# Keep the first twelve groups' normalised input and layer output in SBUF between the second and third phases, and scope setup buffers to the first phase

A Trainium2 kernel in raw Bass, reviewed for correctness before it was run.

## The reference

~~~python
import numpy as np
import jax
import jax.numpy as jnp
def _softmax(x, axis=-1):
    return jax.nn.softmax(x, axis=axis)
def _gelu(x):
    return jax.nn.gelu(x, approximate=True)
def _silu(x):
    return jax.nn.silu(x)
def _sigmoid(x):
    return jax.nn.sigmoid(x)
def _layernorm(x, axis=-1, eps=1e-05):
    m = jnp.mean(x, axis=axis, keepdims=True)
    v = jnp.var(x, axis=axis, keepdims=True)
    return (x - m) / jnp.sqrt(v + eps)
def _scatter_add(tgt, idx, src, axis=0):
    return tgt.at[idx].add(src)
def _segment_sum(src, seg, n):
    return jax.ops.segment_sum(src, seg, n)
kernel_name = 'mk_gnn_preln_d2_gnn_r64_19785d'
def setup_inputs(seed: int=0):
    np.random.seed(seed)
    _w = jnp.asarray
    def _rec_inputs():
        import jax
        import jax.numpy as jnp
        _gk = jax.random.key(seed)
        x = -0.0002117 + 1 * jax.random.normal(jax.random.fold_in(_gk, 1), (50000, 256), jnp.float32)
        src = jax.random.randint(jax.random.fold_in(_gk, 2), (12500,), 0, 50000, jnp.int32)
        dst = jnp.minimum((50000 * jax.random.uniform(jax.random.fold_in(_gk, 3), (12500,)) ** 2.0).astype(jnp.int32), 49999)
        _o = jnp.argsort(dst, stable=True)
        src = src[_o]
        dst = dst[_o]
        edge_attr_256 = -5.16925e-05 + 1.00005 * jax.random.normal(jax.random.fold_in(_gk, 13), (12500, 256), jnp.float32)
        return (x, src, dst, edge_attr_256)
    x, src, dst, edge_attr_256 = _rec_inputs()
    def _L0_gnn_setup():
        import jax, jax.numpy as jnp
        import numpy as np
        N_NODES = 100000
        N_EDGES = 6250
        C = 256
        NUM_GRAPHS = 64
        EPS = 1e-05
        key = jax.random.key(seed)
        ks = jax.random.split(key, 12)
        x = jax.random.normal(ks[0], (N_NODES, C), dtype=jnp.float32)
        edge_index = jax.random.randint(ks[1], (2, N_EDGES), 0, N_NODES, dtype=jnp.int32)
        edge_attr = jax.random.normal(ks[2], (N_EDGES, C), dtype=jnp.float32)
        batch = jnp.sort(jax.random.randint(ks[3], (N_NODES,), 0, NUM_GRAPHS, dtype=jnp.int32))
        s1 = 1.0 / np.sqrt(C)
        s2 = 1.0 / np.sqrt(2 * C)
        W1 = jax.random.normal(ks[4], (C, 2 * C), dtype=jnp.float32) * s1
        b1 = jnp.zeros((2 * C,), dtype=jnp.float32)
        bn_gamma = jnp.ones((2 * C,), dtype=jnp.float32)
        bn_beta = jnp.zeros((2 * C,), dtype=jnp.float32)
        W2 = jax.random.normal(ks[5], (2 * C, C), dtype=jnp.float32) * s2
        b2 = jnp.zeros((C,), dtype=jnp.float32)
        ln_w = jnp.ones((C,), dtype=jnp.float32)
        ln_b = jnp.zeros((C,), dtype=jnp.float32)
        gn_w = jnp.ones((C,), dtype=jnp.float32)
        gn_b = jnp.zeros((C,), dtype=jnp.float32)
        gn_ms = jnp.ones((C,), dtype=jnp.float32)
        return dict(x=x, edge_index=edge_index, edge_attr=edge_attr, batch=batch, W1=W1, b1=b1, bn_gamma=bn_gamma, bn_beta=bn_beta, W2=W2, b2=b2, ln_w=ln_w, ln_b=ln_b, gn_w=gn_w, gn_b=gn_b, gn_ms=gn_ms)
    _L0_gnn_all = _L0_gnn_setup()
    _L0_gnn_in = {k: v for k, v in _L0_gnn_all.items() if k in ('W1', 'b1', 'bn_gamma', 'bn_beta', 'W2', 'b2', 'ln_w', 'ln_b', 'gn_w', 'gn_b', 'gn_ms')}
    del _L0_gnn_all
    def _L1_gnn_setup():
        import jax, jax.numpy as jnp
        import numpy as np
        N_NODES = 10000
        N_EDGES = 5000
        D = 256
        key = jax.random.key(seed)
        k_x, k_w, k_m, k_s, k_d = jax.random.split(key, 5)
        x = jax.random.normal(k_x, (N_NODES, D), dtype=jnp.float32)
        W = jax.random.normal(k_w, (D, D), dtype=jnp.float32)
        M = jax.random.normal(k_m, (D, D), dtype=jnp.float32)
        edge_src = jax.random.randint(k_s, (N_EDGES,), 0, N_NODES, dtype=jnp.int64)
        edge_dst = jax.random.randint(k_d, (N_EDGES,), 0, N_NODES, dtype=jnp.int64)
        return {'x': x, 'W': W, 'M': M, 'edge_src': edge_src, 'edge_dst': edge_dst}
    _L1_gnn_all = _L1_gnn_setup()
    _L1_gnn_in = {k: v for k, v in _L1_gnn_all.items() if k in ('W', 'M')}
    del _L1_gnn_all
    return {'x': x, 'src': src, 'dst': dst, 'edge_attr_256': edge_attr_256, 'L0_gnn_W1': _L0_gnn_in['W1'], 'L0_gnn_b1': _L0_gnn_in['b1'], 'L0_gnn_bn_gamma': _L0_gnn_in['bn_gamma'], 'L0_gnn_bn_beta': _L0_gnn_in['bn_beta'], 'L0_gnn_W2': _L0_gnn_in['W2'], 'L0_gnn_b2': _L0_gnn_in['b2'], 'L0_gnn_ln_w': _L0_gnn_in['ln_w'], 'L0_gnn_ln_b': _L0_gnn_in['ln_b'], 'L0_gnn_gn_w': _L0_gnn_in['gn_w'], 'L0_gnn_gn_b': _L0_gnn_in['gn_b'], 'L0_gnn_gn_ms': _L0_gnn_in['gn_ms'], 'L1_gnn_W': _L1_gnn_in['W'], 'L1_gnn_M': _L1_gnn_in['M']}
def reference(x, src, dst, edge_attr_256, L0_gnn_W1, L0_gnn_b1, L0_gnn_bn_gamma, L0_gnn_bn_beta, L0_gnn_W2, L0_gnn_b2, L0_gnn_ln_w, L0_gnn_ln_b, L0_gnn_gn_w, L0_gnn_gn_b, L0_gnn_gn_ms, L1_gnn_W, L1_gnn_M):
    import jax
    import jax.numpy as jnp
    def _L0_gnn_ref(x, edge_index, edge_attr, batch, W1, b1, bn_gamma, bn_beta, W2, b2, ln_w, ln_b, gn_w, gn_b, gn_ms):
        import jax, jax.numpy as jnp
        import numpy as np
        N_NODES = 100000
        N_EDGES = 6250
        C = 256
        NUM_GRAPHS = 64
        EPS = 1e-05
        src, dst = (edge_index[0], edge_index[1])
        msg = jax.nn.relu(x[src] + edge_attr)
        agg = jnp.zeros_like(x).at[dst].add(msg)
        h = x + agg
        h = h @ W1 + b1
        mu = jnp.mean(h, axis=0)
        var = jnp.mean((h - mu) ** 2, axis=0)
        h = (h - mu) / jnp.sqrt(var + EPS) * bn_gamma + bn_beta
        h = jax.nn.relu(h) @ W2 + b2
        cnt = jax.ops.segment_sum(jnp.ones((h.shape[0],), h.dtype), batch, NUM_GRAPHS)
        denom = jnp.maximum(cnt, 1.0) * C
        mean_g = jax.ops.segment_sum(h.sum(axis=1), batch, NUM_GRAPHS) / denom
        h = h - mean_g[batch][:, None]
        var_g = jax.ops.segment_sum((h * h).sum(axis=1), batch, NUM_GRAPHS) / denom
        h = h * jax.lax.rsqrt(var_g + EPS)[batch][:, None] * ln_w + ln_b
        cnt_c = jnp.maximum(cnt, 1.0)[:, None]
        mean = jax.ops.segment_sum(h, batch, NUM_GRAPHS) / cnt_c
        out = h - mean[batch] * gn_ms
        var2 = jax.ops.segment_sum(out * out, batch, NUM_GRAPHS) / cnt_c
        out = out * jax.lax.rsqrt(var2 + EPS)[batch] * gn_w + gn_b
        out = jax.nn.relu(out)
        return x + out
    def _L1_gnn_ref(x, W, M, edge_src, edge_dst):
        import jax, jax.numpy as jnp
        import numpy as np
        N_NODES = 10000
        N_EDGES = 5000
        D = 256
        self_term = x @ W
        msg = x @ M
        agg = jax.ops.segment_sum(msg[edge_src], edge_dst, num_segments=x.shape[0])
        return jax.nn.relu(self_term + agg)
    edge_index = jnp.stack([src, dst])
    batch0 = jnp.zeros((50000,), jnp.int32)
    h = jnp.maximum(_layernorm(x, axis=-1), 0.0)
    x = x + _L0_gnn_ref(h, edge_index, edge_attr_256, batch0, L0_gnn_W1, L0_gnn_b1, L0_gnn_bn_gamma, L0_gnn_bn_beta, L0_gnn_W2, L0_gnn_b2, L0_gnn_ln_w, L0_gnn_ln_b, L0_gnn_gn_w, L0_gnn_gn_b, L0_gnn_gn_ms)
    h = jnp.maximum(_layernorm(x, axis=-1), 0.0)
    x = x + _L1_gnn_ref(h, L1_gnn_W, L1_gnn_M, src, dst)
    return x
_drawn_inputs = setup_inputs
def setup_inputs(seed=0):
    import zlib
    import numpy as np
    out = dict(_drawn_inputs(seed))
    spreads = {'L0_gnn_b1': (0.0, 2.0),
     'L0_gnn_bn_gamma': (1.0, 0.2),
     'L0_gnn_bn_beta': (0.0, 0.276),
     'L0_gnn_b2': (0.0, 0.573),
     'L0_gnn_ln_w': (1.0, 0.6),
     'L0_gnn_ln_b': (0.0, 0.767),
     'L0_gnn_gn_w': (1.0, 0.2),
     'L0_gnn_gn_b': (0.0, 0.1),
     'L0_gnn_gn_ms': (1.0, 0.2)}
    factors = {}
    for name, (base, spread) in spreads.items():
        noise = np.random.default_rng([zlib.crc32(name.encode()), seed]).standard_normal(out[name].shape)
        drawn = base * np.exp(spread * noise) if base else spread * noise
        out[name] = jnp.asarray(drawn.astype(out[name].dtype))
    for name, factor in factors.items():
        out[name] = (out[name] * factor).astype(out[name].dtype)
    return out
~~~

## The kernel before

This version passed the check below.

Parts that the change does not touch are left out, as marked.

~~~python
import concourse.bass as bass
from concourse import mybir
from contextlib import ExitStack
FP32 = mybir.dt.float32
FP32R = mybir.dt.float32r
I32 = mybir.dt.int32
ALU = mybir.AluOpType
ACT = mybir.ActivationFunctionType
NODES, CH, HID, EDGES = 50000, 256, 512, 12500
P = 128
T = 3
TILES = NODES // P
GROUPS = TILES // T
REST = NODES - P * TILES
NG = GROUPS + 1
GC = P * T
KC = CH // P
HC = HID // P
EP = P - 1
ET = -(-EDGES // EP)
EREST = EDGES - EP * (ET - 1)
ST = -(-EDGES // P)
SREST = EDGES - P * (ST - 1)
NO_ROW = 1 << 20
EPS = 1e-5
# ... lines 26 to 28 left out
def ring(at, size):
    k, u, r, n = at
    assert n % size == 0
    return u % size, r * (n // size) + u // size
def is_int(k):
    return isinstance(k, int)
def inside(at, n):
# ... lines 36 to 41 left out
def columns(k):
    p, n = group_shape(k)
    return p * n
def group_rows(table, k):
    if is_int(k) and k == GROUPS:
        return table[P * TILES:NODES, :].rearrange("(p t) c -> p t c", t=1)
    return table[0:P * TILES, :].rearrange("(p t) c -> p t c", t=TILES)[:, bass.ds(k * T, T), :]
def group_block(table, k):
    return table[k] if is_int(k) else table[bass.ds(k, 1)].rearrange("a p c n -> (a p) c n")
def rounds(eng, step, steps, unroll, peel, flush):
    def one_round(i):
        for u in range(unroll):
# ... lines 54 to 61 left out
GU, EU = 8, 6
AHEAD = 4
def mixed_rounds(eng, group, edge, group_flush, edge_flush):
# ... lines 65 to 78 left out
    for j in range(max(len(left), len(tiles))):
        for kind, k in left[j:j + 1] + tiles[j:j + 1]:
            if kind == "g":
                group((k, k % GU, k // GU, GU))
            else:
                edge((k, k % EU, k // EU, EU))
def gnn_kernel(nc, x, src, dst, edge_attr, W1, b1, bn_gamma, bn_beta, W2, b2, ln_w, ln_b,
               gn_w, gn_b, gn_ms, W, M, out):
    sum_table = nc.dram_tensor("sum_table", (ET * P, CH), FP32, kind="Internal").ap()
    index_table = nc.dram_tensor("index_table", (P, ET, 4), I32, kind="Internal").ap()
    id_table = nc.dram_tensor("id_table", (NODES, 1), I32, kind="Internal").ap()
    dst_table = nc.dram_tensor("dst_table", (ET * P,), I32, kind="Internal").ap()
    sorted_src = nc.dram_tensor("sorted_src", (ST * P, 1), I32, kind="Internal").ap()
    sorted_dst = nc.dram_tensor("sorted_dst", (ST * P, 1), I32, kind="Internal").ap()
    sorted_attr = nc.dram_tensor("sorted_attr", (ST * P, CH), FP32, kind="Internal").ap()
    xh_table = nc.dram_tensor("xh_table", (NODES, CH), FP32, kind="Internal").ap()
    x1_table = nc.dram_tensor("x1_table", (NODES, CH), FP32, kind="Internal").ap()
    yT_table = nc.dram_tensor("yT_table", (NG, P, KC, GC), FP32, kind="Internal").ap()
    with ExitStack() as ctx:
        def sb(name, shape, dt=FP32, scope=ctx):
            return scope.enter_context(nc.sbuf_tensor(name, shape, dt))
        phase = []
        def sem(name):
            phase.append(nc.alloc_semaphore(name))
# ... lines 103 to 105 left out
            nc.all_engine_barrier()
            phase.clear()
        bank = [ctx.enter_context(nc.psum_tensor(f"bank{i}", [P, 512], FP32)) for i in range(2)]
        pair = [ctx.enter_context(nc.psum_tensor(f"pair{i}", [P, 2, 512], FP32)) for i in range(3)]
        ident = sb("ident", [P, P])
        ones = sb("ones", [P, 1])
        but_first = sb("but_first", [P, 1])
        mean_of = sb("mean_of", [P, P])
        eps = sb("eps", [P, 1])
        zeros = sb("zeros", [P, 512])
        no_rows = sb("no_rows", [P, TILES], I32)
        W1s = sb("W1s", [P, KC, HID])
        W2s = sb("W2s", [P, HC, CH])
        W1h = sb("W1h", [P, KC, HID], FP32R)
        W1l = sb("W1l", [P, KC, HID], FP32R)
        W2h = sb("W2h", [P, HC, CH], FP32R)
        W2l = sb("W2l", [P, HC, CH], FP32R)
        Ws = sb("Ws", [P, KC, CH])
        Ms = sb("Ms", [P, KC, CH])
        vec_rows = sb("vec_rows", [24, P])
        vec = sb("vec", [P, 24])
        src_rows = sb("src_rows", [ET, P], I32)
        dst_rows = sb("dst_rows", [ET, P], I32)
        next_rows = sb("next_rows", [ET, P], I32)
        rows_f = sb("rows_f", [ET, 3, P])
        src_f = sb("src_f", [P, ET])
        dst_f = sb("dst_f", [P, ET])
        next_f = sb("next_f", [P, ET])
        last_of = sb("last_of", [P, ET])
        twice_last = sb("twice_last", [P, ET])
        once_last = sb("once_last", [P, ET])
        er_factor = sb("er_factor", [P, ET, 2])
        carry_key = sb("carry_key", [P, ET])
        own_key = sb("own_key", [P, ET])
        key_tmp = sb("key_tmp", [P, ET])
        real_edge = sb("real_edge", [P, ET])
        prev_last = sb("prev_last", [P, ET])
        edge_id = sb("edge_id", [P, ET], I32)
        unsorted = sb("unsorted", [1, 1], I32)
        index = sb("index", [P, ET, 4], I32)
        rstd = sb("rstd", [P, NG * T])
        nmr = sb("nmr", [P, NG * T])
        Dm = sb("Dm", [P, 512])
        sums = sb("sums", [P, 4])
        mh = sb("mh", [P, 2])
        msg_sum = sb("msg_sum", [P, CH])
        WT = sb("WT", [P, KC, HID])
        small = sb("small", [P, 16, 4])
        bnA = sb("bnA", [P, HC])
        bnC = sb("bnC", [P, HC])
        yst = sb("yst", [P, KC, NG, 6])
        ymv = sb("ymv", [P, KC, 2])
        gnP = sb("gnP", [P, KC])
        gnQ = sb("gnQ", [P, KC])
        b1v, gammav, betav = vec[:, 0:4], vec[:, 4:8], vec[:, 8:12]
# ... lines 161 to 163 left out
        SC = 8
        CW = ST * P // SC
# ... lines 166 to 225 left out
        ones_made = sem("ones_made")
        index_made = sem("index_made")
        summed = sem("summed")
        split_loaded = sem("split_loaded")
        split_done = sem("split_done")
        G, B = bank[0], bank[1]
        tot_ps = pair[0][:, 0, 0:CH]
        GH = 4
        with ExitStack() as scope, nc.Block() as block:
            falls = sb("falls", [ET, P + 1], scope=scope)
            any_fall = sb("any_fall", [1, 1], scope=scope)
            place = sb("place", [P, ST, 1], I32, scope=scope)
            edge_pairs = sb("edge_pairs", [P, ST, 2], I32, scope=scope)
            key = sb("key", [P, ST], scope=scope)
            edge_no = sb("edge_no", [P, SC, ST], scope=scope)
            counts = sb("counts", [P, SC, ST], scope=scope)
            chunk_i = sb("chunk_i", [P, CW], I32, scope=scope)
            keys = sb("keys", [P, CW], scope=scope)
            order_i = sb("order_i", [P, CW], I32, scope=scope)
            order_f = sb("order_f", [P, CW], scope=scope)
            apart = sb("apart", [P, CW], scope=scope)
            attr_tile = sb("attr_tile", [P, CH], scope=scope)
            place_tile = sb("place_tile", [P, 1], I32, scope=scope)
            pair_tile = sb("pair_tile", [P, 2], I32, scope=scope)
            xr = sb("xr", [P, GU, T, CH], scope=scope)
            hr = sb("hr", [P, GH, T, CH + 1], scope=scope)
            st6 = sb("st6", [P, GU, T, 6], scope=scope)
            mv = sb("mv", [P, GU, T, 2], scope=scope)
# ... lines 254 to 260 left out
            e_q = sb("e_q", [P, EU, CH], scope=scope)
            e_bc = sb("e_bc", [P, EU, P], I32, scope=scope)
            e_sel = sb("e_sel", [P, EU, P], scope=scope)
            idx = sb("idx", [P, EU, 4], I32, scope=scope)
            est6 = sb("est6", [P, EU, 2, 6], scope=scope)
            emv = sb("emv", [P, EU, 2, 2], scope=scope)
# ... lines 267 to 271 left out
            def _(sp):
                def group(at):
# ... lines 274 to 278 left out
                    after(sp, h_done, k - GU + 1)
                    sp.dma_start(xr[0:p, s, 0:n, :], group_rows(x, k)).then_inc(x_in[s], 16)
                def edge(at):
                    if inside(at, ET):
# ... lines 283 to 309 left out
                sp.dma_start(id_table[0:P * TILES, :].rearrange("(p t) a -> p (t a)", t=TILES),
                             no_rows[:]).then_inc(ids_clear, 16)
                sp.dma_start(id_table[P * TILES:NODES, :], no_rows[0:REST, 0:1]).then_inc(ids_clear, 16)
                sp.wait_ge(flag_made, 1)
                unsorted_sp = sp.value_load(unsorted[0:1, 0:1], min_val=0, max_val=1)
# ... lines 315 to 323 left out
                sp.wait_ge(rows_float, 1)
                sp.dma_start(dst_table.rearrange("(t p) -> t p", p=P), dst_rows[:]).then_inc(dst_out, 16)
                sp.wait_ge(dst_out, 16)
                sp.wait_ge(index_made, 1)
# ... lines 328 to 334 left out
            def _(pool):
                pool.memset(hr[:, :, :, CH:CH + 1], 1.0)
                pool.memset(msg_sum[:], 0.0).then_inc(summed, 1)
                pool.memset(e_ea[0:1, :, :], 0.0)
                pool.memset(but_first[:], 1.0).then_inc(ones_made, 1)
# ... lines 340 to 505 left out
            def _(dve):
# ... lines 507 to 605 left out
                dve.memset(next_rows[:], NO_ROW + 1)
                dve.memset(no_rows[:], NO_ROW).then_inc(pads, 1)
                dve.memset(ones[:], 1.0)
                dve.memset(mean_of[:], 1.0 / CH)
                dve.memset(eps[:], EPS)
                dve.memset(zeros[:], 0.0).then_inc(consts, 1)
                group((0, 0, 0, GU))
                dve.wait_ge(ones_made, 1)
# ... lines 614 to 658 left out
                dve.tensor_copy(dst_rows[:, 0:1], dst_rows[:, P - 1:P])
                dve.tensor_copy(next_rows[:, 0:1], dst_rows[:, P - 1:P]).then_inc(ends_made, 1)
                dve.wait_ge(ends_made, 1)
                dve.tensor_copy(rows_f[:, 0, :], src_rows[:])
                dve.tensor_copy(rows_f[:, 1, :], dst_rows[:])
                dve.tensor_copy(rows_f[:, 2, :], next_rows[:]).then_inc(rows_float, 1)
                group((2, 2, 0, GU))
                dve.wait_ge(turned, 1)
# ... lines 667 to 673 left out
                dve.tensor_copy(index[:, :, 1], dst_f[:])
                dve.tensor_tensor(last_of[:], dst_f[:], next_f[:], ALU.not_equal).then_inc(idx_chain, 1)
                dve.tensor_copy(carry_key[:], dst_f[:])
                dve.tensor_copy(own_key[:], dst_f[:]).then_inc(idx_chain, 1)
# ... lines 678 to 682 left out
                dve.wait_ge(idx_chain, 4)
                dve.tensor_tensor(key_tmp[:], key_tmp[:], dst_f[:], ALU.add).then_inc(idx_chain, 1)
                dve.wait_ge(idx_chain, 5)
                dve.tensor_copy(index[:, :, 2], key_tmp[:])
                dve.wait_ge(pool_consts, 1)
                dve.tensor_copy(index[:, :, 3], edge_id[:])
                dve.tensor_scalar(real_edge[:], dst_f[:], float(NODES), 2.0, ALU.is_lt, ALU.mult).then_inc(idx_chain, 1)
                dve.wait_ge(idx_chain, 6)
                dve.tensor_tensor(twice_last[:], last_of[:], real_edge[:], ALU.mult)
# ... lines 692 to 707 left out
            def _(pe):
# ... lines 709 to 748 left out
                for j in range(3):
                    pe.transpose(pair[1][:, 0, j * P:j * P + ET], rows_f[:, j, :], ident[0:ET, 0:ET])
                pe.matmul(pair[1][:, 1, 0:ET], rows_f[:, 1, P - 1:P].broadcast_to([ET, P]), ident[0:ET, 0:ET],
                          start=True, stop=True).then_inc(turned, 1)
                for k in range(AHEAD):
# ... lines 754 to 757 left out
                pe.wait_ge(summed, ET + 1)
                add(G[:, CH + 2 + P:CH + 3 + P], msg_sum[:, 0:P], but_first[:])
                add(G[:, CH + 3 + P:CH + 4 + P], msg_sum[:, P:CH], but_first[:])
                pe.matmul(G[:, :], zeros[:, 0:P], zeros[:, 0:512], start=False, stop=True, skip_group_check=True)
                pe.matmul(B[:, :], zeros[:, 0:P], zeros[:, 0:512], start=False, stop=True, skip_group_check=True)
        next_phase()
        c0 = sem("c0")
        d_copied = sem("d_copied")
        d_made = sem("d_made")
        t_made = sem("t_made")
        wt_made = sem("wt_made")
        q_made = sem("q_made")
        var_made = sem("var_made")
        sdev_made = sem("sdev_made")
        N = float(NODES)
        bn_ready = sem("bn_ready")
        NU = 4
        x2_in = [sem(f"x2_in{s}") for s in range(NU)]
        a2_in = [sem(f"a2_in{s}") for s in range(NU)]
        y_out = [sem(f"y_out{s}") for s in range(NU)]
        xh_out = [sem(f"xh_out{s}") for s in range(NU)]
        ids_in = sem("ids_in")
        ids_got = sem("ids_got")
        a2_clear = sem("a2_clear")
        h2n_done = sem("h2n_done")
        xh2_done = sem("xh2_done")
        h2_done = sem("h2_done")
# ... lines 785 to 792 left out
        y_kept = sem("y_kept")
        yst_done = sem("yst_done")
        hT_ps, z_ps, y_ps = pair[0], [pair[1][:, 0, :], pair[1][:, 1, :], pair[2][:, 0, :], pair[2][:, 1, :]], bank
        with ExitStack() as scope, nc.Block() as block:
            xr = sb("xr2", [P, NU, T, CH], scope=scope)
            ar = sb("ar2", [P, NU, T, CH], scope=scope)
            hr = sb("hr2", [P, NU, T, CH], scope=scope)
            tH = sb("tH", [P, 2, KC, GC], FP32R, scope=scope)
            tL = sb("tL", [P, 2, KC, GC], FP32R, scope=scope)
            r32 = sb("r32", [P, HC, GC], scope=scope)
            rH = sb("rH", [P, HC, GC], FP32R, scope=scope)
            rL = sb("rL", [P, HC, GC], FP32R, scope=scope)
            yr = sb("yr", [P, NU, KC, GC], scope=scope)
            ids = sb("ids", [P, TILES], I32, scope=scope)
            ids_rest = sb("ids_rest", [P, 1], I32, scope=scope)
            idx = sb("idx2", [P, NU, T], I32, scope=scope)
            @block.sync
            def _(sp):
                sp.dma_start(ids[:], id_table[0:P * TILES, :].rearrange("(p t) a -> p (t a)", t=TILES)
                             ).then_inc(ids_in, 16)
                sp.dma_start(ids_rest[0:REST, :], id_table[P * TILES:NODES, :]).then_inc(ids_in, 16)
                def step(at):
                    if inside(at, NG):
                        k = at[0]
                        s, used = ring(at, NU)
                        p, n = group_shape(k)
                        after(sp, xh_out[s], 16 * used)
                        sp.dma_start(xr[0:p, s, 0:n, :], group_rows(x, k)).then_inc(x2_in[s], 16)
                    three = back(at, 3)
                    if inside(three, NG):
                        k = three[0]
                        s, _ = ring(three, NU)
                        p, n = group_shape(k)
                        sp.wait_ge(xh2_done, k + 1)
                        sp.dma_start(group_rows(xh_table, k), xr[0:p, s, 0:n, :]).then_inc(xh_out[s], 16)
                    six = back(at, 6)
                    if inside(six, NG):
                        k = six[0]
                        s, _ = ring(six, NU)
                        n = columns(k)
                        sp.wait_ge(y_kept, k + 1)
                        sp.dma_start(group_block(yT_table, k)[:, :, 0:n], yr[:, s, :, 0:n]).then_inc(y_out[s], 16)
                rounds(sp, step, NG, NU, 2, 6)
                for s in range(NU):
                    sp.wait_ge(y_out[s], 16 * (-(-(NG - s) // NU)))
                    sp.wait_ge(xh_out[s], 16 * (-(-(NG - s) // NU)))
            @block.gpsimd
            def _(pool):
                pool.wait_ge(ids_in, 32)
                def step(at):
                    if inside(at, NG):
                        k = at[0]
                        s, _ = ring(at, NU)
                        p, n = group_shape(k)
                        after(pool, t2_made, k - NU + 1)
                        pool.nop(nofuse=True)
                        pool.memset(ar[0:p, s, 0:n, :], 0.0)
                        where = ids_rest[0:p, :] if is_int(k) and k == GROUPS else ids[:, bass.ds(k * T, T)]
                        pool.tensor_copy(idx[0:p, s, 0:n], where).then_inc(a2_clear, 1)
                        pool.wait_ge(a2_clear, k + 1)
# ... lines 853 to 856 left out
                                                    bounds_check=ET * P - 1, oob_is_err=False
                                                    ).then_inc(a2_in[s], 16)
                    two = back(at, 2)
                    if inside(two, NG):
                        k = two[0]
                        s, _ = ring(two, NU)
                        p, n = group_shape(k)
                        pool.wait_ge(h2n_done, k + 1)
                        pool.nop(nofuse=True)
                        pool.tensor_tensor(xr[0:p, s, 0:n, :], xr[0:p, s, 0:n, :], hr[0:p, s, 0:n, :],
                                           ALU.add).then_inc(xh2_done, 1)
                rounds(pool, step, NG, NU, 1, 2)
            @block.scalar
            def _(act):
                def norm(at):
                    if not inside(at, NG):
                        return []
                    k = at[0]
                    s, used = ring(at, NU)
                    p, n = group_shape(k)
                    def piece(j):
                        if j == 0:
                            act.wait_ge(x2_in[s], 16 * (used + 1))
                            after(act, h2_done, k - NU + 1)
                            after(act, xh2_done, k - NU + 1)
                        one = act.activation(hr[0:p, s, j, :], xr[0:p, s, j, :], ACT.Relu,
                                             bias=nmr[0:p, bass.ds(k * T + j, 1)],
                                             scale=rstd[0:p, bass.ds(k * T + j, 1)])
                        if j == n - 1:
                            one.then_inc(h2n_done, 1)
                    return [lambda j=j: piece(j) for j in range(n)]
                def hidden(at, m):
                    if not inside(at, NG):
                        return
                    k = at[0]
                    n = columns(k)
                    after(act, rl_kept, (k - 1) * HC + m + 1)
                    act.wait_ge(z_made, k * HC + m + 1)
                    act.activation(r32[:, m, 0:n], z_ps[m][:, 0:n], ACT.Relu, bias=bnC[:, m:m + 1],
                                   scale=bnA[:, m:m + 1]).then_inc(r_kept, 1)
                def keep_y(at):
                    if not inside(at, NG):
                        return
                    k = at[0]
                    s, used = ring(at, NU)
                    n = columns(k)
                    act.wait_ge(y_made, k + 1)
                    after(act, yst_done, k - NU + 1)
                    after(act, y_out[s], 16 * used)
                    for c in range(KC):
                        last = act.activation(yr[:, s, c, 0:n], y_ps[c][:, 0:n], ACT.Identity,
                                              bias=b2v[:, c:c + 1])
                    last.then_inc(y_kept, 1)
                def keep_high(at):
                    if not inside(at, NG):
                        return
                    k = at[0]
                    s, _ = ring(at, 2)
                    n = columns(k)
                    act.wait_ge(t2_made, k + 1)
# ... lines 917 to 930 left out
                act.activation(sums[:, 1:4], G[:, CH + 1 + P:CH + 4 + P], ACT.Copy,
                               scale=1.0 / N).then_inc(d_copied, 1)
                for k in range(2):
                    for piece in norm((k, k, 0, NU)):
                        piece()
                act.wait_ge(var_made, 1)
                act.activation(small[:, 4, :], small[:, 3, :], ACT.Sqrt, bias=eps[:]).then_inc(sdev_made, 1)
                keep_high((0, 0, 0, NU))
                act.wait_ge(bn_ready, 1)
                rounds(act, step, NG, NU, 1, 1)
            @block.vector
            def _(dve):
                def add(at):
                    if not inside(at, NG):
                        return
                    k = at[0]
                    s, used = ring(at, NU)
                    p, n = group_shape(k)
                    dve.wait_ge(h2n_done, k + 1)
                    dve.wait_ge(a2_in[s], 16 * T * used + 16 * n)
                    dve.tensor_tensor(ar[0:p, s, 0:n, :], ar[0:p, s, 0:n, :], hr[0:p, s, 0:n, :],
                                      ALU.add).then_inc(h2_done, 1)
                def keep_low(at):
                    if not inside(at, NG):
                        return
                    k = at[0]
# ... lines 957 to 963 left out
                def stats(at, c):
                    if not inside(at, NG):
                        return
                    k = at[0]
                    s, _ = ring(at, NU)
                    n = columns(k)
                    if c == 0:
                        dve.wait_ge(y_kept, k + 1)
                    one = dve.bn_stats(yst[:, c, bass.ds(k, 1), :].rearrange("p a b -> p (a b)"),
                                       yr[:, s, c, 0:n])
                    if c == KC - 1:
                        one.then_inc(yst_done, 1)
                def high(at, m):
                    if not inside(at, NG):
                        return
                    k = at[0]
                    n = columns(k)
                    dve.wait_ge(r_kept, k * HC + m + 1)
                    after(dve, y_made, k)
                    dve.tensor_copy(rH[:, m, 0:n], r32[:, m, 0:n]).then_inc(rh_kept, 1)
                def low(at, m):
                    if not inside(at, NG):
                        return
                    k = at[0]
# ... lines 988 to 1028 left out
                link(dve.tensor_tensor(small[:, 5, :], b1v, small[:, 5, :], ALU.subtract))
                dve.wait_ge(sdev_made, 1)
                link(dve.reciprocal(small[:, 6, :], small[:, 4, :]))
                link(dve.tensor_tensor(bnA[:], small[:, 6, :], gammav, ALU.mult))
                link(dve.tensor_tensor(small[:, 7, :], bnA[:], small[:, 5, :], ALU.mult))
                dve.tensor_tensor(bnC[:], small[:, 7, :], betav, ALU.add).then_inc(bn_ready, 1)
                add((0, 0, 0, NU))
                add((1, 1, 0, NU))
                keep_low((0, 0, 0, NU))
                rounds(dve, step, NG, NU, 1, 1)
            @block.tensor
            def _(pe):
                def turn(at):
                    if not inside(at, NG):
                        return
                    k = at[0]
                    s, _ = ring(at, NU)
                    p, n = group_shape(k)
                    pe.wait_ge(h2_done, k + 1)
# ... lines 1048 to 1053 left out
                def step(at):
                    if not inside(at, NG):
                        return
                    k = at[0]
# ... lines 1058 to 1109 left out
        RU = 8
        RL = 4
# ... lines 1112 to 1128 left out
        def tile_of(pr, j):
            return pr[:, j // 2, (j % 2) * CH:(j % 2 + 1) * CH]
        def flat(t, p, n):
            return t.rearrange("p a b -> p (a b)")[0:p, 0:n * CH]
        with ExitStack() as scope, nc.Block() as block:
            xhr = sb("xhr", [P, RL, T, CH], scope=scope)
            yr = sb("yr3", [P, RL, KC, GC], scope=scope)
            gr = sb("gr", [P, 2, KC, GC], scope=scope)
            x1r = sb("x1r", [P, RU, T, CH], scope=scope)
            h1r = sb("h1r", [P, 2, T, CH], scope=scope)
            h1T = sb("h1T", [P, 2, KC, GC], scope=scope)
            orr = sb("orr", [P, RL, T, CH], scope=scope)
            st6 = sb("st6_3", [P, RU, T, 6], scope=scope)
            mv = sb("mv_3", [P, RU, T, 2], scope=scope)
            sd = sb("sd_3", [P, RU, T], scope=scope)
            r3 = sb("r3", [P, RU, T], scope=scope)
            n3 = sb("n3", [P, RU, T], scope=scope)
            @block.sync
            def _(sp):
                def step(at):
                    if inside(at, NG):
                        k = at[0]
                        s, _ = ring(at, RL)
                        p, n = group_shape(k)
                        after(sp, x1_done, k - RL + 1)
                        sp.dma_start(xhr[0:p, s, 0:n, :], group_rows(xh_table, k)).then_inc(xh_in[s], 16)
                        c = columns(k)
                        after(sp, g_done, k - RL + 1)
                        sp.dma_start(yr[:, s, :, 0:c], group_block(yT_table, k)[:, :, 0:c]).then_inc(y_in[s], 16)
                    four = back(at, 4)
                    if inside(four, NG):
# ... lines 1160 to 1162 left out
                        sp.wait_ge(x1_done, k + 1)
                        sp.dma_start(group_rows(x1_table, k), x1r[0:p, s, 0:n, :]).then_inc(x1_out[s], 16)
                    late = back(at, 10)
                    if inside(late, NG):
                        k = late[0]
                        s, _ = ring(late, RL)
                        p, n = group_shape(k)
                        sp.wait_ge(o_done, k + 1)
                        sp.dma_start(group_rows(out, k), orr[0:p, s, 0:n, :]).then_inc(o_out[s], 16)
                rounds(sp, step, NG, RU, 2, 10)
                for s in range(RU):
                    sp.wait_ge(x1_out[s], 16 * (-(-(NG - s) // RU)))
                for s in range(RL):
                    sp.wait_ge(o_out[s], 16 * (-(-(NG - s) // RL)))
            @block.scalar
            def _(act):
                def step(at):
                    if inside(at, NG):
                        k = at[0]
                        s, used = ring(at, RL)
                        f, _ = ring(at, 2)
                        m = columns(k)
                        act.wait_ge(y_in[s], 16 * (used + 1))
                        after(act, gt_made, k - 1)
                        for c in range(KC):
                            last = act.activation(gr[:, f, c, 0:m], yr[:, s, c, 0:m], ACT.Relu,
                                                  bias=gnQ[:, c:c + 1], scale=gnP[:, c:c + 1])
                        last.then_inc(g_done, 1)
                    three = back(at, 3)
                    if inside(three, NG):
                        k = three[0]
                        s, _ = ring(three, RU)
                        p, n = group_shape(k)
                        act.wait_ge(var3_done, k + 1)
                        after(act, rc3_done, k - RU + 1)
                        act.activation(sd[0:p, s, 0:n], mv[0:p, s, 0:n, 1], ACT.Sqrt,
                                       bias=eps[0:p, :]).then_inc(sd3_done, 1)
                    six = back(at, 6)
                    if inside(six, NG):
                        k = six[0]
                        s, _ = ring(six, 2)
                        n = columns(k)
                        act.wait_ge(h1t_made, k + 1)
# ... lines 1206 to 1210 left out
                    if inside(four, NG):
# ... lines 1212 to 1217 left out
                        for j in range(n):
                            last = act.activation(h1r[0:p, f, j, :], x1r[0:p, s, j, :], ACT.Relu,
                                                  bias=n3[0:p, s, j:j + 1], scale=r3[0:p, s, j:j + 1])
                        last.then_inc(h1_done, 1)
# ... lines 1222 to 1225 left out
                act.wait_ge(gn_ready, 1)
                rounds(act, step, NG, RU, 2, 6)
            @block.vector
            def _(dve):
                def step(at):
                    one = back(at, 1)
                    if inside(one, NG):
                        k = one[0]
                        s, used = ring(one, RL)
                        b, bused = ring(one, RU)
                        p, n = group_shape(k)
                        dve.wait_ge(xh_in[s], 16 * (used + 1))
                        dve.wait_ge(gt_made, k + 1)
                        after(dve, x1_out[b], 16 * bused)
                        after(dve, h1_done, k - RU + 1)
                        after(dve, o_done, k - RU + 1)
                        dve.tensor_tensor(flat(x1r[:, b, :, :], p, n), flat(xhr[:, s, :, :], p, n),
                                          flat(pair[0][:, :, :], p, n), ALU.add).then_inc(x1_done, 1)
                    four = back(at, 4)
                    if inside(four, NG):
                        k = four[0]
                        s, _ = ring(four, RU)
                        p, n = group_shape(k)
                        dve.wait_ge(sd3_done, k + 1)
                        after(dve, h1_done, k - RU + 1)
                        dve.reciprocal(r3[0:p, s, 0:n], sd[0:p, s, 0:n]).then_inc(rc3_done, 1)
                    two = back(at, 2)
                    if inside(two, NG):
# ... lines 1254 to 1257 left out
                        for j in range(n):
                            last = dve.bn_stats(st6[0:p, s, j, :], x1r[0:p, s, j, :])
                        last.then_inc(st3_done, 1)
                    if inside(four, NG):
# ... lines 1262 to 1265 left out
                        dve.scalar_tensor_tensor(out=n3[0:p, s, 0:n], in0=mv[0:p, s, 0:n, 0], scalar=-1.0,
                                                 in1=r3[0:p, s, 0:n], op0=ALU.mult,
                                                 op1=ALU.mult).then_inc(nb3_done, 1)
                    three = back(at, 3)
                    if inside(three, NG):
                        k = three[0]
                        s, _ = ring(three, RU)
                        p, n = group_shape(k)
                        after(dve, sd3_done, k - RU + 1)
# ... lines 1275 to 1299 left out
                E, V = ymv[:, :, 0], ymv[:, :, 1]
# ... lines 1301 to 1329 left out
            def _(pe):
                def step(at):
# ... lines 1332 to 1343 left out
                    if inside(five, NG):
# ... lines 1345 to 1353 left out
                        last.then_inc(h1t_made, 1)
                    six = back(at, 6)
                    if inside(six, NG):
                        k = six[0]
                        s, _ = ring(six, 2)
                        p, n = group_shape(k)
                        pe.wait_ge(h1t_kept, k + 1)
# ... lines 1361 to 1367 left out
                for c in range(KC):
                    last = pe.matmul(mu, mean_of[:], ymv[:, c, 0:1], start=c == 0, stop=c == KC - 1)
                last.then_inc(mu_made, 1)
                pe.wait_ge(vg_in, 1)
                for c in range(KC):
                    last = pe.matmul(vg, mean_of[:], row[2][:, c:c + 1], start=c == 0, stop=c == KC - 1)
                last.then_inc(vg_made, 1)
                pe.wait_ge(v1_made, 1)
                rounds(pe, step, NG, RU, 2, 6)
        next_phase()
        XU = 14
        XH = 7
        idx4_in = [sem(f"idx4_in{s}") for s in range(XU)]
        sd4_in = [sem(f"sd4_in{s}") for s in range(XU)]
        bc4_in = [sem(f"bc4_in{s}") for s in range(XH)]
        o4_out = [sem(f"o4_out{s}") for s in range(XU)]
        st4_done = sem("st4_done")
        var4_done = sem("var4_done")
        sd4_done = sem("sd4_done")
# ... lines 1387 to 1395 left out
        o4_done = sem("o4_done")
        with ExitStack() as scope, nc.Block() as block:
            e_s = sb("f_s", [P, XU, CH], scope=scope)
            e_d = sb("f_d", [P, XU, CH], scope=scope)
# ... lines 1400 to 1403 left out
            e_sT = sb("f_sT", [P, XH, KC, P], scope=scope)
            e_bc = sb("f_bc", [P, XH, P], I32, scope=scope)
            e_sel = sb("f_sel", [P, XH, P], scope=scope)
            e_go = sb("f_go", [P, XH, P], scope=scope)
            idx = sb("f_idx", [P, XU, 4], I32, scope=scope)
            est6 = sb("f_st6", [P, XU, 2, 6], scope=scope)
            emv = sb("f_mv", [P, XU, 2, 2], scope=scope)
# ... lines 1411 to 1587 left out
_INS = ['x', 'src', 'dst', 'edge_attr_256', 'L0_gnn_W1', 'L0_gnn_b1', 'L0_gnn_bn_gamma', 'L0_gnn_bn_beta',
        'L0_gnn_W2', 'L0_gnn_b2', 'L0_gnn_ln_w', 'L0_gnn_ln_b', 'L0_gnn_gn_w', 'L0_gnn_gn_b', 'L0_gnn_gn_ms',
        'L1_gnn_W', 'L1_gnn_M']
def kernel(**inputs):
# ... lines 1592 to 1597 left out
    for name in _INS:
        a = _np.ascontiguousarray(inputs[name])
        arrays[f"in_{name}"] = a
        args.append(nc.dram_tensor(f"in_{name}", a.shape, _mybir.dt.from_np(a.dtype), kind="ExternalInput").ap())
    out = nc.dram_tensor("out", (NODES, CH), _mybir.dt.float32, kind="ExternalOutput").ap()
# ... lines 1603 to 1606 left out
~~~

## The change

The second phase stores each group's `xh` and `yT` blocks to DRAM, and the third phase loads them back. This version keeps the first `KEPT = 12` groups of both in the SBUF tensors `xh_kept` and `y_stays`, so their stores and reloads disappear. Buffers needed only in the first phase move into that phase's scope to make room. The second phase peels `NPEEL = 5` rounds on SP, Pool, ACT and DVE so that every kept group has a Python integer index there, and the waits on store and load counts are reduced by the kept share.

~~~diff
--- before.py
+++ after.py
@@ -111,10 +111,8 @@
         ones = sb("ones", [P, 1])
         but_first = sb("but_first", [P, 1])
         mean_of = sb("mean_of", [P, P])
         eps = sb("eps", [P, 1])
-        zeros = sb("zeros", [P, 512])
-        no_rows = sb("no_rows", [P, TILES], I32)
         W1s = sb("W1s", [P, KC, HID])
         W2s = sb("W2s", [P, HC, CH])
         W1h = sb("W1h", [P, KC, HID], FP32R)
         W1l = sb("W1l", [P, KC, HID], FP32R)
@@ -123,23 +121,14 @@
         Ws = sb("Ws", [P, KC, CH])
         Ms = sb("Ms", [P, KC, CH])
         vec_rows = sb("vec_rows", [24, P])
         vec = sb("vec", [P, 24])
-        src_rows = sb("src_rows", [ET, P], I32)
-        dst_rows = sb("dst_rows", [ET, P], I32)
-        next_rows = sb("next_rows", [ET, P], I32)
-        rows_f = sb("rows_f", [ET, 3, P])
-        src_f = sb("src_f", [P, ET])
         dst_f = sb("dst_f", [P, ET])
-        next_f = sb("next_f", [P, ET])
         last_of = sb("last_of", [P, ET])
         twice_last = sb("twice_last", [P, ET])
         once_last = sb("once_last", [P, ET])
-        er_factor = sb("er_factor", [P, ET, 2])
         carry_key = sb("carry_key", [P, ET])
         own_key = sb("own_key", [P, ET])
-        key_tmp = sb("key_tmp", [P, ET])
-        real_edge = sb("real_edge", [P, ET])
         prev_last = sb("prev_last", [P, ET])
         edge_id = sb("edge_id", [P, ET], I32)
         unsorted = sb("unsorted", [1, 1], I32)
         index = sb("index", [P, ET, 4], I32)
@@ -147,9 +136,8 @@
         nmr = sb("nmr", [P, NG * T])
         Dm = sb("Dm", [P, 512])
         sums = sb("sums", [P, 4])
         mh = sb("mh", [P, 2])
-        msg_sum = sb("msg_sum", [P, CH])
         WT = sb("WT", [P, KC, HID])
         small = sb("small", [P, 16, 4])
         bnA = sb("bnA", [P, HC])
         bnC = sb("bnC", [P, HC])
@@ -231,8 +219,20 @@
         G, B = bank[0], bank[1]
         tot_ps = pair[0][:, 0, 0:CH]
         GH = 4
         with ExitStack() as scope, nc.Block() as block:
+            zeros = sb("zeros", [P, 512], scope=scope)
+            no_rows = sb("no_rows", [P, TILES], I32, scope=scope)
+            src_rows = sb("src_rows", [ET, P], I32, scope=scope)
+            dst_rows = sb("dst_rows", [ET, P], I32, scope=scope)
+            next_rows = sb("next_rows", [ET, P], I32, scope=scope)
+            rows_f = sb("rows_f", [ET, 3, P], scope=scope)
+            src_f = sb("src_f", [P, ET], scope=scope)
+            next_f = sb("next_f", [P, ET], scope=scope)
+            er_factor = sb("er_factor", [P, ET, 2], scope=scope)
+            msg_sum = sb("msg_sum", [P, CH], scope=scope)
+            key_tmp = sb("key_tmp", [P, ET], scope=scope)
+            real_edge = sb("real_edge", [P, ET], scope=scope)
             falls = sb("falls", [ET, P + 1], scope=scope)
             any_fall = sb("any_fall", [1, 1], scope=scope)
             place = sb("place", [P, ST, 1], I32, scope=scope)
             edge_pairs = sb("edge_pairs", [P, ST, 2], I32, scope=scope)
@@ -771,8 +771,15 @@
         sdev_made = sem("sdev_made")
         N = float(NODES)
         bn_ready = sem("bn_ready")
         NU = 4
+        KEPT = 3 * NU
+        NPEEL = KEPT // NU + 2
+        kept = ctx.enter_context(ExitStack())
+        xh_kept = sb("xh_kept", [P, KEPT, T, CH], scope=kept)
+        y_stays = sb("y_stays", [P, KEPT, KC, GC], scope=kept)
+        def stays(k):
+            return is_int(k) and k < KEPT
         x2_in = [sem(f"x2_in{s}") for s in range(NU)]
         a2_in = [sem(f"a2_in{s}") for s in range(NU)]
         y_out = [sem(f"y_out{s}") for s in range(NU)]
         xh_out = [sem(f"xh_out{s}") for s in range(NU)]
@@ -805,8 +812,12 @@
             yr = sb("yr", [P, NU, KC, GC], scope=scope)
             ids = sb("ids", [P, TILES], I32, scope=scope)
             ids_rest = sb("ids_rest", [P, 1], I32, scope=scope)
             idx = sb("idx2", [P, NU, T], I32, scope=scope)
+            def xbuf(k, s):
+                return xh_kept[:, k, :, :] if stays(k) else xr[:, s, :, :]
+            def ybuf(k, s):
+                return y_stays[:, k, :, :] if stays(k) else yr[:, s, :, :]
             @block.sync
             def _(sp):
                 sp.dma_start(ids[:], id_table[0:P * TILES, :].rearrange("(p t) a -> p (t a)", t=TILES)
                              ).then_inc(ids_in, 16)
@@ -815,28 +826,30 @@
                     if inside(at, NG):
                         k = at[0]
                         s, used = ring(at, NU)
                         p, n = group_shape(k)
-                        after(sp, xh_out[s], 16 * used)
-                        sp.dma_start(xr[0:p, s, 0:n, :], group_rows(x, k)).then_inc(x2_in[s], 16)
+                        if not stays(k):
+                            after(sp, xh_out[s], 16 * (used - KEPT // NU))
+                        sp.dma_start(xbuf(k, s)[0:p, 0:n, :], group_rows(x, k)).then_inc(x2_in[s], 16)
                     three = back(at, 3)
-                    if inside(three, NG):
+                    if inside(three, NG) and not stays(three[0]):
                         k = three[0]
                         s, _ = ring(three, NU)
                         p, n = group_shape(k)
                         sp.wait_ge(xh2_done, k + 1)
                         sp.dma_start(group_rows(xh_table, k), xr[0:p, s, 0:n, :]).then_inc(xh_out[s], 16)
                     six = back(at, 6)
-                    if inside(six, NG):
+                    if inside(six, NG) and not stays(six[0]):
                         k = six[0]
                         s, _ = ring(six, NU)
                         n = columns(k)
                         sp.wait_ge(y_kept, k + 1)
                         sp.dma_start(group_block(yT_table, k)[:, :, 0:n], yr[:, s, :, 0:n]).then_inc(y_out[s], 16)
-                rounds(sp, step, NG, NU, 2, 6)
+                rounds(sp, step, NG, NU, NPEEL, 6)
                 for s in range(NU):
-                    sp.wait_ge(y_out[s], 16 * (-(-(NG - s) // NU)))
-                    sp.wait_ge(xh_out[s], 16 * (-(-(NG - s) // NU)))
+                    stored = -(-(NG - s) // NU) - KEPT // NU
+                    sp.wait_ge(y_out[s], 16 * stored)
+                    sp.wait_ge(xh_out[s], 16 * stored)
             @block.gpsimd
             def _(pool):
                 pool.wait_ge(ids_in, 32)
                 def step(at):
@@ -862,11 +875,11 @@
                         s, _ = ring(two, NU)
                         p, n = group_shape(k)
                         pool.wait_ge(h2n_done, k + 1)
                         pool.nop(nofuse=True)
-                        pool.tensor_tensor(xr[0:p, s, 0:n, :], xr[0:p, s, 0:n, :], hr[0:p, s, 0:n, :],
+                        pool.tensor_tensor(xbuf(k, s)[0:p, 0:n, :], xbuf(k, s)[0:p, 0:n, :], hr[0:p, s, 0:n, :],
                                            ALU.add).then_inc(xh2_done, 1)
-                rounds(pool, step, NG, NU, 1, 2)
+                rounds(pool, step, NG, NU, NPEEL, 2)
             @block.scalar
             def _(act):
                 def norm(at):
                     if not inside(at, NG):
@@ -878,9 +891,9 @@
                         if j == 0:
                             act.wait_ge(x2_in[s], 16 * (used + 1))
                             after(act, h2_done, k - NU + 1)
                             after(act, xh2_done, k - NU + 1)
-                        one = act.activation(hr[0:p, s, j, :], xr[0:p, s, j, :], ACT.Relu,
+                        one = act.activation(hr[0:p, s, j, :], xbuf(k, s)[0:p, j, :], ACT.Relu,
                                              bias=nmr[0:p, bass.ds(k * T + j, 1)],
                                              scale=rstd[0:p, bass.ds(k * T + j, 1)])
                         if j == n - 1:
                             one.then_inc(h2n_done, 1)
@@ -900,12 +913,13 @@
                     k = at[0]
                     s, used = ring(at, NU)
                     n = columns(k)
                     act.wait_ge(y_made, k + 1)
-                    after(act, yst_done, k - NU + 1)
-                    after(act, y_out[s], 16 * used)
+                    if not stays(k):
+                        after(act, yst_done, k - NU + 1)
+                        after(act, y_out[s], 16 * (used - KEPT // NU))
                     for c in range(KC):
-                        last = act.activation(yr[:, s, c, 0:n], y_ps[c][:, 0:n], ACT.Identity,
+                        last = act.activation(ybuf(k, s)[:, c, 0:n], y_ps[c][:, 0:n], ACT.Identity,
                                               bias=b2v[:, c:c + 1])
                     last.then_inc(y_kept, 1)
                 def keep_high(at):
                     if not inside(at, NG):
@@ -936,9 +950,9 @@
                 act.wait_ge(var_made, 1)
                 act.activation(small[:, 4, :], small[:, 3, :], ACT.Sqrt, bias=eps[:]).then_inc(sdev_made, 1)
                 keep_high((0, 0, 0, NU))
                 act.wait_ge(bn_ready, 1)
-                rounds(act, step, NG, NU, 1, 1)
+                rounds(act, step, NG, NU, NPEEL, 1)
             @block.vector
             def _(dve):
                 def add(at):
                     if not inside(at, NG):
@@ -969,9 +983,9 @@
                     n = columns(k)
                     if c == 0:
                         dve.wait_ge(y_kept, k + 1)
                     one = dve.bn_stats(yst[:, c, bass.ds(k, 1), :].rearrange("p a b -> p (a b)"),
-                                       yr[:, s, c, 0:n])
+                                       ybuf(k, s)[:, c, 0:n])
                     if c == KC - 1:
                         one.then_inc(yst_done, 1)
                 def high(at, m):
                     if not inside(at, NG):
@@ -1034,9 +1048,9 @@
                 dve.tensor_tensor(bnC[:], small[:, 7, :], betav, ALU.add).then_inc(bn_ready, 1)
                 add((0, 0, 0, NU))
                 add((1, 1, 0, NU))
                 keep_low((0, 0, 0, NU))
-                rounds(dve, step, NG, NU, 1, 1)
+                rounds(dve, step, NG, NU, NPEEL, 1)
             @block.tensor
             def _(pe):
                 def turn(at):
                     if not inside(at, NG):
@@ -1145,9 +1159,9 @@
             n3 = sb("n3", [P, RU, T], scope=scope)
             @block.sync
             def _(sp):
                 def step(at):
-                    if inside(at, NG):
+                    if inside(at, NG) and not stays(at[0]):
                         k = at[0]
                         s, _ = ring(at, RL)
                         p, n = group_shape(k)
                         after(sp, x1_done, k - RL + 1)
@@ -1181,12 +1195,14 @@
                         k = at[0]
                         s, used = ring(at, RL)
                         f, _ = ring(at, 2)
                         m = columns(k)
-                        act.wait_ge(y_in[s], 16 * (used + 1))
+                        if not stays(k):
+                            act.wait_ge(y_in[s], 16 * (used + 1 - KEPT // RL))
+                        y = y_stays[:, k, :, :] if stays(k) else yr[:, s, :, :]
                         after(act, gt_made, k - 1)
                         for c in range(KC):
-                            last = act.activation(gr[:, f, c, 0:m], yr[:, s, c, 0:m], ACT.Relu,
+                            last = act.activation(gr[:, f, c, 0:m], y[:, c, 0:m], ACT.Relu,
                                                   bias=gnQ[:, c:c + 1], scale=gnP[:, c:c + 1])
                         last.then_inc(g_done, 1)
                     three = back(at, 3)
                     if inside(three, NG):
@@ -1233,14 +1249,16 @@
                         k = one[0]
                         s, used = ring(one, RL)
                         b, bused = ring(one, RU)
                         p, n = group_shape(k)
-                        dve.wait_ge(xh_in[s], 16 * (used + 1))
+                        if not stays(k):
+                            dve.wait_ge(xh_in[s], 16 * (used + 1 - KEPT // RL))
+                        xh = xh_kept[:, k, :, :] if stays(k) else xhr[:, s, :, :]
                         dve.wait_ge(gt_made, k + 1)
                         after(dve, x1_out[b], 16 * bused)
                         after(dve, h1_done, k - RU + 1)
                         after(dve, o_done, k - RU + 1)
-                        dve.tensor_tensor(flat(x1r[:, b, :, :], p, n), flat(xhr[:, s, :, :], p, n),
+                        dve.tensor_tensor(flat(x1r[:, b, :, :], p, n), flat(xh, p, n),
                                           flat(pair[0][:, :, :], p, n), ALU.add).then_inc(x1_done, 1)
                     four = back(at, 4)
                     if inside(four, NG):
                         k = four[0]
@@ -1373,8 +1391,9 @@
                     last = pe.matmul(vg, mean_of[:], row[2][:, c:c + 1], start=c == 0, stop=c == KC - 1)
                 last.then_inc(vg_made, 1)
                 pe.wait_ge(v1_made, 1)
                 rounds(pe, step, NG, RU, 2, 6)
+        kept.close()
         next_phase()
         XU = 14
         XH = 7
         idx4_in = [sem(f"idx4_in{s}") for s in range(XU)]
~~~

## The check

The check is the build for the chip, then a run in the instruction-level simulator with its race detector on. The run must end, and the outputs must be finite and agree with the reference within bounds. The ways it can end:

A. it passes
B. a data race: two accesses to the same memory (SBUF, PSUM or DRAM) that nothing orders, a PSUM bank conflict among them
C. a semaphore race: a wait that different increments can meet, or an increment or clear that is not ordered with a wait and can change what the wait sees
D. deadlock or hang: instructions wait on each other for ever, whether the build finds the cycle, the simulator stops, or the run times out
E. NaN or inf turns up in an output or on the way
F. wrong values: finite, but they differ from the reference by more than the check allows
G. a read of memory that was never written or still holds another tile's data, or an access out of bounds
H. the build refuses the kernel: no space, an operand or instruction that the hardware rules do not allow, or a check of the builder such as low-precision accumulation
I. the chip stops the program with an error

## The review, before the run

**Least trusted: `x2_in[s]` in the second phase.** There are only four of these semaphores, one for each `s = k % 4`. Before the change, `after(sp, xh_out[s], 16 * used)` held load k until the store of k-4 had landed. That store followed `xh2_done`, `h2n_done` and ACT's own wait on `x2_in[s]`. At most one load per semaphore was therefore outstanding.

Now the wait sits under `if not stays(k)`, and the store branches are skipped for kept groups. Tracing SP:
- k = 0 to 11 have no wait at all.
- k = 12 to 15 compute `16 * (3 - 3) = 0`, so `after` has nothing to wait for.
- The first real wait is `sp.wait_ge(xh2_done, k + 1)` in the `three` branch of step 15, after load 15 is issued.

The loads of groups 0, 4, 8 and 12 all add 16 to `x2_in[0]` with nothing between them. Slots 1 to 3 behave alike.

ACT still runs `act.wait_ge(x2_in[s], 16 * (used + 1))`. For group 0 it waits for 16, which parts of load 0 and load 4 can make up together. For group 4 it waits for 32 while loads 8 and 12 are also in flight.

The destinations in `xh_kept` are distinct, so no bytes are overwritten, but the count no longer names one load. Issue on the same SP queue does not repair this. The Trainium skill's "DMA: Bandwidth & Descriptors" page says that completions are not FIFO per issuing engine, and that two in-flight DMAs on one semaphore can satisfy the earlier wait too soon. Everywhere else visible, the kernel keeps one load set per semaphore in flight (`x_in[s]`, `a2_in[s]`, `xh_in[s]`). A race detector should object to the wait itself. The cure is a semaphore per kept group, or ordering load k after the wait for k-4.

**Checked and found sound:**
- **Space.** Persistent tensors take about 51.0 KB per partition, the kept pair 73.7 KB and the second phase 81.5 KB. That is about 206.2 KB against about 212,800 bytes usable. The third phase is similar. Without the scope moves the total would be about 216 KB.
- **Lifetime.** `kept` opens after the first scope closes and closes after the third, in stack order. The phase barrier separates the moved buffers from their reuse. Visible uses of `zeros`, `no_rows`, `msg_sum` and the row buffers are all in the first phase. `er_factor` cannot be seen in use, so a small doubt remains.
- **Peeling.** Register indices start at k = 20 in the second phase on the engines that use `stays`. The deepest look-back is 6, giving 14, which is at least 12, so `stays` returning False is right. The third phase peels 16 where visible. DVE's look-back of 1 gives 15, although DVE's own `rounds` call is not shown.
- **Store counts.** `stored` is 30 for slot 0 (groups 12 to 128) and 29 for slot 3 (15 to 127), matching the stores issued. Group 16 waits for 16 on `xh_out[0]`, which is the store of group 12.
- **`keep_y`.** Kept groups write fresh `y_stays` blocks. Group 12 is the first writer of `yr` slot 0, and group 16 waits for one store.
- **In-place add on Pool.** It follows `h2n_done`, hence ACT's read.
- **Third phase.** Group 12 waits for `16 * (3 + 1 - 3) = 16`, the first load on its semaphore. Later loads are held by `x1_done` and `g_done`, so one is in flight per slot. Skipped groups are never read from DRAM.
- **Deadlock.** The change removes waits or lowers their targets in step with the removed increments.
- **Shapes and numerics.** `xh_kept[:, k]` and `y_stays[:, k]` have the same layout as the ring slots, and the arithmetic is unchanged.

Chances: A 17%, B 7%, C 66%, D 1%, E 1%, F 1%, G 3%, H 4%, I 0%.

Forecast: C.

## The result

The version failed with a semaphore race.

~~~text
SemaphoreRace: Activation (I-5251) waits for semaphore $109 x2_in0 >= 16, which can be met by SP (I-4524) (incremented it to 16) and also by SP (I-4528) (incremented it to 32): on hardware the wait may pass after either.
~~~

## The repair

A later version passed the same check. Against the failing version:

~~~diff
--- before.py
+++ after.py
@@ -821,19 +821,21 @@
             def _(sp):
                 sp.dma_start(ids[:], id_table[0:P * TILES, :].rearrange("(p t) a -> p (t a)", t=TILES)
                              ).then_inc(ids_in, 16)
                 sp.dma_start(ids_rest[0:REST, :], id_table[P * TILES:NODES, :]).then_inc(ids_in, 16)
                 def step(at):
                     if inside(at, NG):
                         k = at[0]
                         s, used = ring(at, NU)
                         p, n = group_shape(k)
-                        if not stays(k):
+                        if is_int(k) and k < KEPT + NU:
+                            after(sp, h2n_done, k - NU + 1)
+                        else:
                             after(sp, xh_out[s], 16 * (used - KEPT // NU))
                         sp.dma_start(xbuf(k, s)[0:p, 0:n, :], group_rows(x, k)).then_inc(x2_in[s], 16)
                     three = back(at, 3)
                     if inside(three, NG) and not stays(three[0]):
                         k = three[0]
                         s, _ = ring(three, NU)
                         p, n = group_shape(k)
                         sp.wait_ge(xh2_done, k + 1)
                         sp.dma_start(group_rows(xh_table, k), xr[0:p, s, 0:n, :]).then_inc(xh_out[s], 16)
~~~

## Why

**The fault.** In the second phase, SP's load of group k adds 16 to `x2_in[s]`, with `s` = k mod 4. ACT's `norm` waits for that load with `act.wait_ge(x2_in[s], 16 * (used + 1))`. The count identifies load k if load k+4 cannot add to the same semaphore before ACT has passed this wait.

Before the change, `after(sp, xh_out[s], 16 * used)` ensured that. Load k+4 waited for the store of group k. That store came after `xh2_done`, which came after `h2n_done`, which ACT raised after its wait. The line protected the ring slot and kept the semaphore's steps apart.

The change gave the kept groups their own blocks, so the slot no longer needed protection. The wait moved under `if not stays(k)`, and the semaphore lost its protection too. Groups 0 to 11 load with no wait. Groups 12 to 15 call `after` with 16 * (3 - 3) = 0. The store branches of the early steps are skipped as well.

**The message.** SP's steps 0 to 4 now each emit only a load: the `three` and `six` branches either look back before group 0 or find a kept group. Load 4 is therefore the fourth instruction after load 0, and the two named SP instructions, I-4524 and I-4528, are four apart. The counts agree: load 0 brings `x2_in0` to 16 and load 4 brings it to 32. ACT's wait for 16 is the one for group 0. With both loads in flight, either can satisfy it.

By the same arithmetic the waits for groups 4 and 8 on this semaphore, and those on the other three, are exposed too. The tool printed only this one.

**The repair.** For integer k below `KEPT + NU` = 16, SP now executes `after(sp, h2n_done, k - NU + 1)`. A count of k - 3 on `h2n_done` means groups 0 to k-4 are normalised. ACT's wait for group k-4 precedes the activation that makes this increment. So load k adds to `x2_in[s]` only after the earlier wait on it has passed, and only load k can raise the count from 16 * used to 16 * (used + 1). For k below 4 the target is at most 0, and no earlier load shares the semaphore.

The bound 16, not 12, matters. Groups 12 to 15 are not kept, but their `xh_out` target is 0. With a bound of 12, load 12 could still overlap ACT's wait for group 8.

From group 16 on, the `else` branch is the failing version's line. Group 16 waits for 16 on `xh_out[0]`, the store of group 12, which again follows ACT's wait.

This is a cure: it restores a real order between the wait and the next increment. The cost is that SP runs at most four loads ahead of ACT. Nothing else differs, so the scope moves, the peeling, the reduced store and load counts (apart from the `xh_out` target of 0 for groups 12 to 15) and the third phase needed no repair. They pass the check as written.

A separate semaphore for each kept group would also give each wait a single meaning; not run. The evidence does not show whether more reports would have followed the first.

## On a chip

Yes, it could do harm: the skill's DMA page says that when two DMAs in flight share a semaphore, early engine completions of the second can fill the count for the first, and it reports stale data seen that way on trn2. Here ACT could read part of `xh_kept` for group 0 before its load had landed. This rests on that page and the code; no chip run of this kernel is shown.

## The review in hindsight

The review named the fault, the semaphore and the letter. The deciding step was to ask what else the removed wait had done: "At most one load per semaphore was therefore outstanding." It then traced SP with numbers, including groups 12 to 15, where `16 * (3 - 3) = 0` waits for nothing although those groups are not kept. That is the range the repair has to cover with `k < KEPT + NU`.

It also separated the two hazards, "so no bytes are overwritten, but the count no longer names one load", which decided between a data race and a semaphore race. Of its two cures, "ordering load k after the wait for k-4" is what the repair does through `h2n_done`. The places it called sound on space, store counts, peeling and the third phase were left as they were by the repair, and that version passed.

## What to carry to other kernels

When a change gives data its own buffer and drops the wait that guarded the old slot, check what else that wait ordered. If loads that are waited for one by one still share a semaphore, check that each is held until its issuer or the consumer has passed a wait for the previous load on it, even when the destinations are distinct. Check also the first trips after the special range, where a target reduced by a constant can come out as zero and wait for nothing.
